# A change to a kernel

A Trainium2 kernel in raw Bass. Each change is traced through the code before it is run; then its result is given, and at the end why.

## The inputs

From the reference program:

~~~python
kernel_name = 'mk_adj_preln_d2_adj_r2_8a39d0'
~~~

The reference program's inputs, by name, type and shape:

~~~text
x: float32 [32, 256, 256]
adj: int32 [32, 256, 256]
L0_gnn_attn_w: float32 [3, 512]
L0_gnn_attn_b: float32 [3]
L0_gnn_W1: float32 [3, 256, 1024]
L0_gnn_b1: float32 [3, 1024]
L0_gnn_W2: float32 [3, 1024, 256]
L0_gnn_b2: float32 [3, 256]
L0_gnn_g1: float32 [3, 256]
L0_gnn_beta1: float32 [3, 256]
L0_gnn_g2: float32 [3, 256]
L0_gnn_beta2: float32 [3, 256]
L1_gnn_W: float32 [256, 256]
L1_gnn_a: float32 [512, 1]
~~~

## The kernel

This version passes the check below.

~~~python
import concourse.bass as bass
from concourse import mybir
from contextlib import ExitStack
def gnn_adjacency_kernel(nc, x, adj, vectors, attn_b, w1, b1, w2, w_out, a_out, neg_mask, out):
    F32 = mybir.dt.float32
    F32R = mybir.dt.float32r
    BF16 = mybir.dt.bfloat16
    I32 = mybir.dt.int32
    ALU = mybir.AluOpType
    ACT = mybir.ActivationFunctionType
    AX = mybir.AxisListType
    P = 128
    BATCH, N, D = x.shape
    LAYERS, HIDDEN = w1.shape[0], w1.shape[2]
    GRAPHS = 2
    GROUPS = BATCH // GRAPHS
    NB = N // P
    KB = D // P
    TILES = GRAPHS * NB
    FB = HIDDEN // P
    TOK = TILES * P
    UNITS = LAYERS * GROUPS
    EPS = 1e-5
    SLOPE = 0.2
    TOP = 16
    DMA = 16
    VEC = ("w_src", "w_dst", "gamma1", "beta1", "b2", "gamma2", "beta2")
    NV = len(VEC)
    x_rows = x.rearrange("b n d -> (b n) d")
    adj_rows = adj.rearrange("b n d -> (b n) d")
    out_rows = out.rearrange("b n d -> (b n) d")
    def dram_group(rows, g):
        return rows[bass.ds(g * TOK, TOK), :].rearrange("(c p) d -> p c d", p=P)
    ctx = ExitStack()
    with ctx:
        def sb(name, shape, dt):
            return ctx.enter_context(nc.sbuf_tensor(name, shape, dt))
        def sem(name):
            return ctx.enter_context(nc.semaphore(name))
        state = sb("state", [P, GROUPS, TILES, D], F32)
        w1_hi = sb("w1_hi", [P, KB, HIDDEN], F32R)
        w1_lo = sb("w1_lo", [P, KB, HIDDEN], F32R)
        w2_hi = sb("w2_hi", [P, FB, D], F32R)
        w2_lo = sb("w2_lo", [P, FB, D], F32R)
        w_raw = sb("w_raw", [P, 2, 1024], F32)
        vec = sb("vec", [P, LAYERS, NV, D], F32)
        mask = sb("mask", [P, 2, TILES, N], BF16)
        prob = sb("prob", [P, TILES, N], F32)
        x_hi = sb("x_hi", [P, TILES, D], F32R)
        x_lo = sb("x_lo", [P, TILES, D], F32R)
        pt_hi = sb("pt_hi", [P, GRAPHS, NB, N], F32R)
        pt_lo = sb("pt_lo", [P, GRAPHS, NB, N], F32R)
        h = sb("h", [P, TILES, D], F32)
        h_bias = sb("h_bias", [P, 2, TILES, D], F32)
        ht_hi = sb("ht_hi", [P, KB, TOK], F32R)
        ht_lo = sb("ht_lo", [P, KB, TOK], F32R)
        g_raw = sb("g_raw", [P, 2, TOK], F32)
        gt_hi = sb("gt_hi", [P, FB, TOK], F32R)
        gt_lo = sb("gt_lo", [P, FB, TOK], F32R)
        ident = sb("ident", [P, P], F32)
        ident_r = sb("ident_r", [P, P], F32R)
        neg_diag = sb("neg_diag", [P, P], BF16)
        b1_col = sb("b1_col", [P, LAYERS * FB], F32)
        ab_col = sb("ab_col", [P, LAYERS], F32)
        src_dst = sb("src_dst", [P, 2, TILES], F32)
        src_b = sb("src_b", [P, TILES], F32)
        dst_hi = sb("dst_hi", [P, TILES], F32R)
        dst_lo = sb("dst_lo", [P, TILES], F32R)
        neg_max = sb("neg_max", [P, TILES], F32)
        row_sum = sb("row_sum", [P, TILES], F32)
        row_inv = sb("row_inv", [P, TILES], F32)
        neg_inv = sb("neg_inv", [P, TILES], F32)
        stats = sb("stats", [P, TILES, 6], F32)
        mean_var = sb("mean_var", [P, TILES, 2], F32)
        var_eps = sb("var_eps", [P, TILES], F32)
        rstd = sb("rstd", [P, TILES], F32)
        minus_half = sb("minus_half", [P, TILES], F32)
        top8 = sb("top8", [P, TILES, 8], F32)
        next8 = sb("next8", [P, TILES, 8], F32)
        mask_dram = nc.dram_tensor("mask_store", [GROUPS, P, TILES * N], BF16, kind="Internal").ap()
        z_ps = ctx.enter_context(nc.psum_tensor("z_ps", [P, 2, TOK], F32))
        y_ps = ctx.enter_context(nc.psum_tensor("y_ps", [P, TILES, D], F32))
        s_ps = ctx.enter_context(nc.psum_tensor("s_ps", [P, TILES, D], F32))
        t_ps = ctx.enter_context(nc.psum_tensor("t_ps", [P, 2, TOK], F32))
        wh_hi = [gt_hi[:, 2 * i:2 * i + 2, :].rearrange("p f (c d) -> p (f c) d", d=D)
                 for i in range(2)]
        wh_lo = [gt_lo[:, 2 * i:2 * i + 2, :].rearrange("p f (c d) -> p (f c) d", d=D)
                 for i in range(2)]
        elu = [vec[:, 1 + i, 0:TILES, :] for i in range(2)]
        wh_unused = vec[:, 0, 2:2 + TILES, :].bitcast(BF16).rearrange("p c (s n) -> p c s n", s=2)
        agg_ps = z_ps[:, :, :].rearrange("p b (c d) -> p (b c) d", d=D)
        wo_hi, wo_lo = w1_hi[:, 0, :], w1_lo[:, 0, :]
        const_loaded = sem("const_loaded")
        const_set = sem("const_set")
        ident_set = sem("ident_set")
        x_loaded = [sem(f"x_loaded{i}") for i in range(2)]
        adj_loaded = [sem(f"adj_loaded{i}") for i in range(2)]
        adj_eye = sem("adj_eye")
        mask_made = sem("mask_made")
        mask_stored = sem("mask_stored")
        in_normed = sem("in_normed")
        x_ready = sem("x_ready")
        w_loaded = [sem(f"w_loaded{i}") for i in range(2)]
        w_hi_done = sem("w_hi_done")
        w_split = sem("w_split")
        mask_loaded = sem("mask_loaded")
        node_scores = sem("node_scores")
        src_done = sem("src_done")
        dst_hi_done = sem("dst_hi_done")
        dst_done = sem("dst_done")
        x_hi_done = sem("x_hi_done")
        x_split = sem("x_split")
        scores_done = sem("scores_done")
        edges_done = sem("edges_done")
        leaky_done = sem("leaky_done")
        max_done = sem("max_done")
        exp_done = sem("exp_done")
        inv_done = sem("inv_done")
        neg_inv_done = sem("neg_inv_done")
        pt_done = sem("pt_done")
        pt_hi_done = sem("pt_hi_done")
        pt_split = sem("pt_split")
        agg_done = sem("agg_done")
        res1_done = sem("res1_done")
        stats_done = sem("stats_done")
        aggr_done = sem("aggr_done")
        eps_done = sem("eps_done")
        rstd_done = sem("rstd_done")
        norm1_done = sem("norm1_done")
        gamma1_done = sem("gamma1_done")
        h_done = sem("h_done")
        h_bias_done = sem("h_bias_done")
        ht_done = sem("ht_done")
        ht_hi_done = sem("ht_hi_done")
        ht_split = sem("ht_split")
        z_done = sem("z_done")
        g_done = sem("g_done")
        g_hi_done = sem("g_hi_done")
        g_split = sem("g_split")
        y_done = sem("y_done")
        res2_done = sem("res2_done")
        norm2_done = sem("norm2_done")
        gamma2_done = sem("gamma2_done")
        xin_loaded = [sem(f"xin_loaded{i}") for i in range(2)]
        adj2_loaded = [sem(f"adj2_loaded{i}") for i in range(2)]
        wo_loaded = sem("wo_loaded")
        wo_hi_done = sem("wo_hi_done")
        wo_split = sem("wo_split")
        x1_done = sem("x1_done")
        norm3_done = sem("norm3_done")
        mask3_done = sem("mask3_done")
        wh_done = sem("wh_done")
        wh_hi_done = sem("wh_hi_done")
        top8_done = sem("top8_done")
        replaced = sem("replaced")
        next8_done = sem("next8_done")
        kept_done = sem("kept_done")
        neg_part = sem("neg_part")
        pos_part = sem("pos_part")
        elu_exp = sem("elu_exp")
        elu_done = sem("elu_done")
        out_ready = sem("out_ready")
        out_stored = [sem(f"out_stored{i}") for i in range(2)]
        block = ctx.enter_context(nc.Block())
        def final_steps(eng, step):
            step(0, 0)
            with eng.Fori(0, GROUPS // 2 - 1) as i:
                step(2 * i + 1, 1)
                step(2 * i + 2, 0)
            step(GROUPS - 1, 1)
        def wait_alone(eng, semaphore, count):
            eng.wait_ge(semaphore, count)
            eng.nop(nofuse=True)
        CHUNKS = 4
        NORMS_IN = GROUPS
        def norm1_index(u):
            return NORMS_IN + (0 if isinstance(u, int) and u == 0 else 2 * u - 1)
        def norm2_index(t):
            last = isinstance(t, int) and t == UNITS - 1
            return NORMS_IN + 2 * t + (1 if last else 2)
        def norm3_index(d):
            return NORMS_IN + 2 * UNITS + d
        def weight_chunk(hi, k):
            w1_part, w2_part = (w1_hi, w2_hi) if hi else (w1_lo, w2_lo)
            if k < 2:
                return w1_part[:, k, :]
            return w2_part[:, (k - 2) * 4:(k - 1) * 4, :].rearrange("p f d -> p (f d)")
        @block.sync
        def _(sp):
            sp.dma_start(ident[:, :], neg_mask[:, 0:P]).then_inc(const_loaded, DMA)
            sp.dma_start(g_raw[:, 0, 0:P], neg_mask[:, P:2 * P]).then_inc(const_loaded, DMA)
            sp.dma_start(b1_col[:, :], b1).then_inc(const_loaded, DMA)
            sp.dma_start(ab_col[:, :], attn_b.partition_broadcast(P)).then_inc(const_loaded, DMA)
            sp.dma_start(vec[:, :, :, :].rearrange("p l v d -> p (l v d)"),
                         vectors.partition_broadcast(P)).then_inc(const_loaded, DMA)
            def load_group(g, slot):
                sp.dma_start(state[:, bass.ds(g, 1), :, :].rearrange("p g c d -> p (g c) d"),
                             dram_group(x_rows, g)).then_inc(x_loaded[slot], DMA)
                sp.dma_start(h_bias[:, slot, :, :].bitcast(I32),
                             dram_group(adj_rows, g)).then_inc(adj_loaded[slot], DMA)
            def store_mask(g, slot):
                wait_alone(sp, mask_made, g + 1)
                sp.dma_start(mask_dram[bass.ds(g, 1), :, :].rearrange("g p n -> (g p) n"),
                             mask[:, slot, :, :].rearrange("p c n -> p (c n)")
                             ).then_inc(mask_stored, DMA)
                wait_alone(sp, mask_stored, DMA * (g + 1))
            load_group(0, 0)
            load_group(1, 1)
            with sp.Fori(0, GROUPS // 2 - 1) as i:
                for slot in range(2):
                    g = 2 * i + slot
                    store_mask(g, slot)
                    load_group(g + 2, slot)
            for slot in range(2):
                store_mask(GROUPS - 2 + slot, slot)
            def load_mask(u):
                slot = u % 2
                g = u % GROUPS
                if not (isinstance(u, int) and u == 0):
                    wait_alone(sp, mask_loaded, DMA * u)
                if not (isinstance(u, int) and u < 2):
                    wait_alone(sp, scores_done, u - 1)
                sp.dma_start(mask[:, bass.ds(slot, 1), :, :].rearrange("p s c n -> p (s c n)"),
                             mask_dram[bass.ds(g, 1), :, :].rearrange("g p n -> (g p) n")
                             ).then_inc(mask_loaded, DMA)
            def load_weights(l, k):
                if k < 2:
                    src = w1[bass.ds(l, 1), k * P:(k + 1) * P, :].rearrange("l p n -> (l p) n")
                    dst = w_raw[:, k % 2, :]
                else:
                    f0 = (k - 2) * 4
                    src = w2[bass.ds(l, 1), f0 * P:(f0 + 4) * P, :].rearrange(
                        "l (f p) d -> p (l f) d", p=P)
                    dst = w_raw[:, k % 2, :].rearrange("p (f d) -> p f d", f=4)
                if not (isinstance(l, int) and l == 0 and k < 2):
                    wait_alone(sp, w_split, CHUNKS * l + k - 1)
                sp.dma_start(dst, src).then_inc(w_loaded[k % 2], DMA)
            def layer_loads(l, units):
                load_weights(l, 2)
                load_weights(l, 3)
                with sp.Fori(0, units) as g:
                    load_mask(l * GROUPS + g + 3)
            load_mask(0)
            load_mask(1)
            load_weights(0, 0)
            load_weights(0, 1)
            load_mask(2)
            with sp.Fori(0, LAYERS - 1) as l:
                layer_loads(l, GROUPS)
                load_weights(l + 1, 0)
                load_weights(l + 1, 1)
            layer_loads(LAYERS - 1, GROUPS - 3)
            wait_alone(sp, g_split, FB * UNITS)
            sp.dma_start(g_raw[:, 0, :].rearrange("p (k d) -> p k d", k=KB),
                         w_out.rearrange("(k p) d -> p k d", p=P)).then_inc(wo_loaded, DMA)
            wait_alone(sp, x_ready, GROUPS + UNITS)
            sp.dma_start(vec[:, 0, 0:2, :].rearrange("p v d -> p (v d)"),
                         a_out.partition_broadcast(P)).then_inc(wo_loaded, DMA)
            def load_again(d, slot):
                if isinstance(d, int) and d < 2:
                    wait_alone(sp, w_split, CHUNKS * LAYERS)
                    wait_alone(sp, res2_done, 2 * UNITS)
                else:
                    wait_alone(sp, x1_done, d - 1)
                    wait_alone(sp, mask3_done, d - 1)
                sp.dma_start(w_raw[:, slot, :].rearrange("p (c d) -> p c d", c=TILES),
                             dram_group(x_rows, d)).then_inc(xin_loaded[slot], DMA)
                sp.dma_start(h_bias[:, slot, :, :].bitcast(I32),
                             dram_group(adj_rows, d)).then_inc(adj2_loaded[slot], DMA)
            def store_out(d, slot):
                wait_alone(sp, out_ready, d + 1)
                sp.dma_start(dram_group(out_rows, d),
                             state[:, bass.ds(d, 1), :, :].rearrange("p g c d -> p (g c) d")
                             ).then_inc(out_stored[slot], DMA)
            load_again(0, 0)
            load_again(1, 1)
            load_again(2, 0)
            with sp.Fori(0, GROUPS // 2 - 2) as i:
                for slot in range(2):
                    store_out(2 * i + slot, slot)
                    load_again(2 * i + slot + 3, 1 - slot)
            store_out(GROUPS - 4, 0)
            load_again(GROUPS - 1, 1)
            for d in range(GROUPS - 3, GROUPS):
                store_out(d, d % 2)
            for slot in range(2):
                sp.wait_ge(out_stored[slot], DMA * (GROUPS // 2))
        @block.gpsimd
        def _(pool):
            nc.gpsimd.memset(minus_half[:, :], -0.5).then_inc(const_set, 1)
            pool.wait_ge(const_set, 1)
            def root(n):
                wait_alone(pool, aggr_done, n + 1)
                nc.gpsimd.tensor_scalar(var_eps[:, :], mean_var[:, :, 1], EPS, None, ALU.add
                                        ).then_inc(eps_done, 1)
                wait_alone(pool, eps_done, n + 1)
                nc.gpsimd.tensor_tensor(rstd[:, :], var_eps[:, :], minus_half[:, :], ALU.pow
                                        ).then_inc(rstd_done, 1)
            def row(l, name, tiles=TILES):
                return vec[:, bass.ds(l, 1), VEC.index(name), :].to_broadcast([P, tiles, D])
            def unit_state(u):
                return state[:, bass.ds(u % GROUPS, 1), :, :].rearrange("p g c d -> p (g c) d")
            def attend(u):
                wait_alone(pool, x_ready, u + 1)
                if not (isinstance(u, int) and u == 0):
                    wait_alone(pool, agg_done, u)
                nc.gpsimd.tensor_copy(x_hi[:, :, :], unit_state(u)).then_inc(x_hi_done, 1)
            def gather_scale(l, u):
                root(norm1_index(u))
                wait_alone(pool, norm1_done, u + 1)
                nc.gpsimd.tensor_tensor(h[:, :, :], h[:, :, :], row(l, "gamma1"), ALU.mult
                                        ).then_inc(gamma1_done, 1)
                wait_alone(pool, gamma1_done, u + 1)
                nc.gpsimd.tensor_tensor(h[:, :, :], h[:, :, :], row(l, "beta1"), ALU.add
                                        ).then_inc(h_done, 1)
            def gather_bias(l, u):
                wait_alone(pool, h_done, u + 1)
                nc.gpsimd.tensor_tensor(
                    h_bias[:, bass.ds(u % 2, 1), :, :].rearrange("p s c d -> p (s c) d"),
                    h[:, :, :], row(l, "b2"), ALU.add).then_inc(h_bias_done, 1)
            def feed_scale(l, t):
                root(norm2_index(t))
                wait_alone(pool, norm2_done, t + 1)
                nc.gpsimd.tensor_tensor(unit_state(t), unit_state(t), row(l, "gamma2"), ALU.mult
                                        ).then_inc(gamma2_done, 1)
                wait_alone(pool, gamma2_done, t + 1)
                nc.gpsimd.tensor_tensor(unit_state(t), unit_state(t), row(l, "beta2"), ALU.add
                                        ).then_inc(x_ready, 1)
            def step(l, t, l_next=None, l_after=None):
                if l_next is not None:
                    gather_scale(l_next, t + 1)
                if l_after is not None:
                    attend(t + 2)
                if l_next is not None:
                    gather_bias(l_next, t + 1)
                feed_scale(l, t)
            with pool.Fori(0, GROUPS) as g:
                root(g)
            attend(0)
            gather_scale(0, 0)
            gather_bias(0, 0)
            attend(1)
            with pool.Fori(0, LAYERS - 1) as l:
                with pool.Fori(0, GROUPS) as g:
                    t = l * GROUPS + g
                    step(l, t, (t + 1) // GROUPS, (t + 2) // GROUPS)
            last, t0 = LAYERS - 1, (LAYERS - 1) * GROUPS
            with pool.Fori(0, GROUPS - 2) as g:
                step(last, t0 + g, last, last)
            step(last, UNITS - 2, last)
            step(last, UNITS - 1)
            def add_input(d, slot, k):
                wait_alone(pool, xin_loaded[slot], DMA * (k + 1))
                nc.gpsimd.tensor_tensor(unit_state(d), unit_state(d),
                                        w_raw[:, slot, :].rearrange("p (c d) -> p c d", c=TILES),
                                        ALU.add).then_inc(x1_done, 1)
            def final_mask(d, slot, k):
                wait_alone(pool, adj2_loaded[slot], DMA * (k + 1))
                wait_alone(pool, scores_done, UNITS + d - 1)
                nc.gpsimd.tensor_scalar(mask[:, slot, :, :], h_bias[:, slot, :, :].bitcast(I32),
                                        0.0, 1.0, ALU.is_gt, ALU.subtract).then_inc(mask3_done, 1)
            def add_result(d, slot):
                wait_alone(pool, elu_done, d + 1)
                nc.gpsimd.tensor_tensor(unit_state(d), unit_state(d), elu[slot], ALU.add
                                        ).then_inc(out_ready, 1)
            def final_step(k, p):
                last = isinstance(k, int) and k == GROUPS - 1
                if not last:
                    root(norm3_index(k + 1))
                    final_mask(k + 1, 1 - p, (k + 1) // 2)
                if not (isinstance(k, int) and k == 0):
                    add_result(k - 1, 1 - p)
                if not (isinstance(k, int) and k + 2 >= GROUPS):
                    add_input(k + 2, p, (k + 2) // 2)
            add_input(0, 0, 0)
            root(norm3_index(0))
            final_mask(0, 0, 0)
            add_input(1, 1, 0)
            final_step(0, 0)
            with pool.Fori(0, GROUPS // 2 - 2) as i:
                final_step(2 * i + 1, 1)
                final_step(2 * i + 2, 0)
            final_step(GROUPS - 3, 1)
            final_step(GROUPS - 2, 0)
            final_step(GROUPS - 1, 1)
            add_result(GROUPS - 1, 1)
        @block.scalar
        def _(act):
            def unit_state(u):
                return state[:, bass.ds(u % GROUPS, 1), :, :].rearrange("p g c d -> p (g c d)")
            with act.Fori(0, GROUPS) as g:
                act.wait_ge(in_normed, g + 1)
                nc.scalar.activation(unit_state(g), unit_state(g), ACT.Relu).then_inc(x_ready, 1)
            def edge_scores(u):
                act.wait_ge(scores_done, u + 1)
                act.wait_ge(src_done, u + 1)
                if not (isinstance(u, int) and u == 0):
                    act.wait_ge(pt_done, u)
                for c in range(TILES):
                    ins = nc.scalar.activation(prob[:, c, :], s_ps[:, c, :], ACT.Identity,
                                               bias=src_b[:, c:c + 1])
                ins.then_inc(edges_done, 1)
            def exps(u):
                act.wait_ge(max_done, u + 1)
                for c in range(TILES):
                    ins = nc.scalar.activation(prob[:, c, :], prob[:, c, :], ACT.Exp,
                                               bias=neg_max[:, c:c + 1],
                                               accum_out=row_sum[:, c:c + 1])
                ins.then_inc(exp_done, 1)
            def transposed_hi(u):
                if not (isinstance(u, int) and u == 0):
                    act.wait_ge(agg_done, u)
                act.wait_ge(pt_done, u + 1)
                for b in range(GRAPHS):
                    nc.scalar.activation(pt_hi[:, b, :, :].rearrange("p j i -> p (j i)"),
                                         t_ps[:, b, :], ACT.Copy).then_inc(pt_hi_done, 1)
            def h_hi(v, func=ACT.Copy, base=0):
                if not base:
                    if not (isinstance(v, int) and v == 0):
                        act.wait_ge(z_done, FB * v)
                act.wait_ge(ht_done, v + base + 1)
                for k in range(KB):
                    nc.scalar.activation(ht_hi[:, k, :], t_ps[:, k, :], func).then_inc(ht_hi_done, 1)
            def gelu(l, t, f):
                act.wait_ge(z_done, FB * t + f + 1)
                if f >= 2:
                    act.wait_ge(g_split, FB * t + f - 1)
                nc.scalar.activation(g_raw[:, f % 2, :], z_ps[:, f % 2, :], ACT.Gelu,
                                     bias=b1_col[:, bass.ds(l * FB + f, 1)]).then_inc(g_done, 1)
                act.wait_ge(g_done, FB * t + f + 1)
                nc.scalar.activation(gt_hi[:, f, :], g_raw[:, f % 2, :], ACT.Copy
                                     ).then_inc(g_hi_done, 1)
            def split_weights(l):
                for k in range(CHUNKS):
                    act.wait_ge(w_loaded[k % 2], DMA * (2 * l + k // 2 + 1))
                    nc.scalar.activation(weight_chunk(True, k), w_raw[:, k % 2, :], ACT.Copy
                                         ).then_inc(w_hi_done, 1)
            def step(l, t, gathers=True, attends=True):
                for f in range(FB):
                    if f == 2 and gathers:
                        transposed_hi(t + 1)
                    gelu(l, t, f)
                if attends:
                    edge_scores(t + 2)
                    exps(t + 2)
                if gathers:
                    h_hi(t + 1)
            edge_scores(0)
            exps(0)
            transposed_hi(0)
            h_hi(0)
            edge_scores(1)
            exps(1)
            with act.Fori(0, LAYERS - 1) as l:
                split_weights(l)
                with act.Fori(0, GROUPS) as g:
                    step(l, l * GROUPS + g)
            last, t0 = LAYERS - 1, (LAYERS - 1) * GROUPS
            split_weights(last)
            with act.Fori(0, GROUPS - 2) as g:
                step(last, t0 + g)
            step(last, UNITS - 2, attends=False)
            step(last, UNITS - 1, gathers=False, attends=False)
            act.wait_ge(wo_loaded, 2 * DMA)
            nc.scalar.activation(wo_hi[:, 0:KB * D], g_raw[:, 0, :], ACT.Copy
                                 ).then_inc(wo_hi_done, 1)
            def project_hi(d, p):
                for b in range(2):
                    act.wait_ge(wh_done, 2 * d + b + 1)
                    nc.scalar.activation(wh_hi[p][:, 2 * b:2 * b + 2, :],
                                         y_ps[:, 2 * b:2 * b + 2, :], ACT.Copy
                                         ).then_inc(wh_hi_done, 1)
            def elu_parts(d, p):
                act.wait_ge(agg_done, UNITS + d + 1)
                act.wait_ge(neg_inv_done, d + 1)
                if not (isinstance(d, int) and d < 2):
                    act.wait_ge(out_ready, d - 1)
                for c in range(TILES):
                    nc.scalar.activation(elu[p][:, c, :], agg_ps[:, c, :], ACT.Relu,
                                         scale=neg_inv[:, c:c + 1]).then_inc(neg_part, 1)
                for c in range(TILES):
                    ins = nc.scalar.activation(agg_ps[:, c, :], agg_ps[:, c, :], ACT.Relu,
                                               scale=row_inv[:, c:c + 1])
                ins.then_inc(pos_part, 1)
                act.wait_ge(neg_part, TILES * (d + 1))
                nc.scalar.activation(elu[p], elu[p], ACT.Exp, scale=-1.0).then_inc(elu_exp, 1)
            def final_step(k, p):
                exps(UNITS + k)
                if not (isinstance(k, int) and k == GROUPS - 1):
                    h_hi(k + 1, ACT.Relu, UNITS)
                    project_hi(k + 1, 1 - p)
                transposed_hi(UNITS + k)
                if not (isinstance(k, int) and k == GROUPS - 1):
                    edge_scores(UNITS + k + 1)
                elu_parts(k, p)
            h_hi(0, ACT.Relu, UNITS)
            project_hi(0, 0)
            edge_scores(UNITS)
            final_steps(act, final_step)
        @block.tensor
        def _(pe):
            def split_product(out_ap, pairs, first=True, last=True):
                for n, (l_hi, l_lo, r_hi, r_lo) in enumerate(pairs):
                    nc.tensor.matmul(out_ap, l_hi, r_hi, start=(first and n == 0), stop=False)
                    nc.tensor.matmul(out_ap, l_hi, r_lo, start=False, stop=False)
                    ins = nc.tensor.matmul(out_ap, l_lo, r_hi, start=False,
                                           stop=(last and n == len(pairs) - 1))
                return ins
            def scores(u, slot=None):
                if slot is None:
                    pe.wait_ge(mask_loaded, DMA * (u + 1))
                    slot = u % 2
                pe.wait_ge(dst_done, u + 1)
                for c in range(TILES):
                    first = c // NB * NB
                    nc.tensor.matmul(s_ps[:, c, :], neg_diag[:, :],
                                     mask[:, bass.ds(slot, 1), c, :].rearrange("p s n -> p (s n)"),
                                     start=True, stop=False)
                    for j in range(NB):
                        cols = s_ps[:, c, j * P:(j + 1) * P]
                        for part in (dst_hi, dst_lo):
                            ins = nc.tensor.matmul(
                                cols, part[:, first + j:first + j + 1].to_broadcast([P, P]),
                                ident_r[:, :], start=False,
                                stop=(part is dst_lo and j == NB - 1))
                ins.then_inc(scores_done, 1)
            def transpose_prob(u, ready):
                pe.wait_ge(ready[0], ready[1])
                for b in range(GRAPHS):
                    for j in range(NB):
                        for i in range(NB):
                            at = j * N + i * P
                            ins = nc.tensor.transpose(t_ps[:, b, at:at + P],
                                                      prob[:, b * NB + i, j * P:(j + 1) * P],
                                                      ident[:, :])
                ins.then_inc(pt_done, 1)
            def aggregate(u, to=s_ps, feat_hi=x_hi, feat_lo=x_lo):
                pe.wait_ge(pt_split, GRAPHS * (u + 1))
                pe.wait_ge(x_split, u + 1)
                for b in range(GRAPHS):
                    for i in range(NB):
                        at = slice(i * P, (i + 1) * P)
                        ins = split_product(to[:, b * NB + i, :],
                                            [(pt_hi[:, b, j, at], pt_lo[:, b, j, at],
                                              feat_hi[:, b * NB + j, :], feat_lo[:, b * NB + j, :])
                                             for j in range(NB)])
                ins.then_inc(agg_done, 1)
            def transpose_h(ready):
                pe.wait_ge(ready[0], ready[1])
                for k in range(KB):
                    for c in range(TILES):
                        ins = nc.tensor.transpose(t_ps[:, k, c * P:(c + 1) * P],
                                                  h[:, c, k * P:(k + 1) * P], ident[:, :])
                ins.then_inc(ht_done, 1)
            def expand(t, f):
                if f == 0:
                    pe.wait_ge(ht_split, KB * (t + 1))
                if f >= 2:
                    pe.wait_ge(g_done, FB * t + f - 1)
                at = slice(f * P, (f + 1) * P)
                split_product(z_ps[:, f % 2, :],
                              [(w1_hi[:, k, at], w1_lo[:, k, at], ht_hi[:, k, :], ht_lo[:, k, :])
                               for k in range(KB)]).then_inc(z_done, 1)
            def contract(t, c):
                at = slice(c * P, (c + 1) * P)
                for f in range(FB):
                    if c == 0:
                        pe.wait_ge(g_split, FB * t + f + 1)
                    pairs = [(gt_hi[:, f, at], gt_lo[:, f, at], w2_hi[:, f, :], w2_lo[:, f, :])]
                    ins = split_product(y_ps[:, c, :], pairs, f == 0, f == FB - 1)
                if c % 2:
                    ins.then_inc(y_done, 1)
            def step(t, gathers=True, attends=True):
                for f in range(FB):
                    if f == 2 and gathers:
                        transpose_prob(t + 1, (exp_done, t + 2))
                    if f == 4 and gathers:
                        aggregate(t + 1)
                    expand(t, f)
                if attends:
                    pe.wait_ge(res1_done, t + 2)
                    scores(t + 2)
                contract(t, 0)
                contract(t, 1)
                contract(t, 2)
                if gathers:
                    transpose_h((h_done, t + 2))
                contract(t, 3)
            pe.wait_ge(ident_set, 3)
            scores(0)
            transpose_prob(0, (exp_done, 1))
            aggregate(0)
            pe.wait_ge(pt_split, GRAPHS)
            transpose_h((h_done, 1))
            pe.wait_ge(res1_done, 1)
            scores(1)
            with pe.Fori(0, LAYERS - 1) as l:
                wait_alone(pe, w_split, CHUNKS * (l + 1))
                with pe.Fori(0, GROUPS) as g:
                    step(l * GROUPS + g)
            t0 = (LAYERS - 1) * GROUPS
            pe.wait_ge(w_split, CHUNKS * LAYERS)
            with pe.Fori(0, GROUPS - 2) as g:
                step(t0 + g)
            step(UNITS - 2, attends=False)
            step(UNITS - 1, gathers=False, attends=False)
            def project(d):
                pe.wait_ge(ht_split, KB * (UNITS + d + 1))
                if not (isinstance(d, int) and d == 0):
                    pe.wait_ge(dst_done, UNITS + d)
                    pe.wait_ge(x_split, UNITS + d)
                for c in range(TILES):
                    at = slice(c * P, (c + 1) * P)
                    ins = split_product(y_ps[:, c, :],
                                        [(ht_hi[:, k, at], ht_lo[:, k, at],
                                          wo_hi[:, k * D:(k + 1) * D],
                                          wo_lo[:, k * D:(k + 1) * D]) for k in range(KB)])
                    if c % 2:
                        ins.then_inc(wh_done, 1)
            def final_scores(d, p):
                pe.wait_ge(mask3_done, d + 1)
                scores(UNITS + d, p)
            def final_step(k, p):
                more = not (isinstance(k, int) and k == GROUPS - 1)
                if more:
                    pe.wait_ge(pt_split, GRAPHS * (UNITS + k))
                    transpose_h((norm3_done, k + 2))
                    project(k + 1)
                    pe.wait_ge(ht_split, KB * (UNITS + k + 2))
                transpose_prob(UNITS + k, (kept_done, k + 1))
                if more:
                    final_scores(k + 1, 1 - p)
                aggregate(UNITS + k, agg_ps, wh_hi[p], wh_lo[p])
            pe.wait_ge(wo_split, 1)
            transpose_h((norm3_done, 1))
            project(0)
            final_scores(0, 0)
            final_steps(pe, final_step)
        @block.vector
        def _(dve):
            def unit_state(u):
                return state[:, bass.ds(u % GROUPS, 1), :, :].rearrange("p g c d -> p (g c) d")
            def tile_state(u, c):
                return state[:, bass.ds(u % GROUPS, 1), c, :].rearrange("p g d -> p (g d)")
            def moments(n, rows):
                for c in range(TILES):
                    ins = nc.vector.bn_stats(stats[:, c, :], rows(c))
                ins.then_inc(stats_done, 1)
                wait_alone(dve, stats_done, n + 1)
                for c in range(TILES):
                    ins = nc.vector.bn_aggr(mean_var[:, c, :], stats[:, c, :])
                ins.then_inc(aggr_done, 1)
            def normalise(n, rows, to, done):
                dve.wait_ge(rstd_done, n + 1)
                for c in range(TILES):
                    ins = nc.vector.tensor_scalar(to(c), rows(c), mean_var[:, c, 0:1],
                                                  rstd[:, c:c + 1], ALU.subtract, ALU.mult)
                ins.then_inc(done, 1)
            dve.wait_ge(const_loaded, 5 * DMA)
            nc.vector.tensor_copy(ident_r[:, :], ident[:, :]).then_inc(ident_set, 1)
            nc.vector.tensor_copy(neg_diag[:, :], g_raw[:, 0, 0:P]).then_inc(ident_set, 2)
            def enter(g, slot, k):
                dve.wait_ge(adj_loaded[slot], DMA * (k + 1))
                edges = h_bias[:, slot, :, :].bitcast(I32)
                for i in range(NB):
                    own = edges[:, i:TILES:NB, i * P:(i + 1) * P]
                    ins = nc.vector.tensor_tensor(own, own, ident[:, :].unsqueeze(1).to_broadcast(
                        [P, GRAPHS, P]), ALU.add)
                ins.then_inc(adj_eye, 1)
                wait_alone(dve, x_loaded[slot], DMA * (k + 1))
                for c in range(TILES):
                    ins = nc.vector.bn_stats(stats[:, c, :], tile_state(g, c))
                ins.then_inc(stats_done, 1)
                wait_alone(dve, stats_done, g + 1)
                for c in range(TILES):
                    ins = nc.vector.bn_aggr(mean_var[:, c, :], stats[:, c, :])
                ins.then_inc(aggr_done, 1)
                dve.wait_ge(adj_eye, g + 1)
                nc.vector.tensor_scalar(mask[:, slot, :, :], edges, 0.0, 1.0, ALU.is_gt,
                                        ALU.subtract).then_inc(mask_made, 1)
                normalise(g, lambda c: tile_state(g, c), lambda c: tile_state(g, c), in_normed)
            with dve.Fori(0, GROUPS // 2) as k:
                for slot in range(2):
                    enter(2 * k + slot, slot, k)
            prob_unused = prob[:, :, :].bitcast(BF16).rearrange("p c (s n) -> p c s n", s=2)
            def node_products(rows, s, w, unused=prob_unused):
                for c in range(TILES):
                    ins = nc.vector.scalar_tensor_tensor(
                        unused[:, c, s, :], rows(c), 1.0, w, ALU.mult, ALU.mult,
                        accum_out=src_dst[:, s, c:c + 1])
                return ins
            def node_scores_end(u, ins, bias):
                ins.then_inc(node_scores, 1)
                dve.wait_ge(node_scores, u + 1)
                nc.vector.tensor_copy(dst_hi[:, :], src_dst[:, 1, :]).then_inc(dst_hi_done, 1)
                if bias is None:
                    nc.vector.tensor_copy(src_b[:, :], src_dst[:, 0, :]).then_inc(src_done, 1)
                else:
                    nc.vector.tensor_scalar(src_b[:, :], src_dst[:, 0, :], bias, None, ALU.add
                                            ).then_inc(src_done, 1)
                dve.wait_ge(dst_hi_done, u + 1)
                nc.vector.tensor_tensor(dst_lo[:, :], src_dst[:, 1, :], dst_hi[:, :].bitcast(F32),
                                        ALU.subtract).then_inc(dst_done, 1)
            def layer_row(l, name):
                return vec[:, bass.ds(l, 1), VEC.index(name), :].rearrange("p l d -> p (l d)")
            def source_scores(l, u):
                dve.wait_ge(x_ready, u + 1)
                if not (isinstance(u, int) and u == 0):
                    dve.wait_ge(pt_done, u)
                node_products(lambda c: tile_state(u, c), 0, layer_row(l, "w_src"))
            def target_scores(l, u):
                ins = node_products(lambda c: tile_state(u, c), 1, layer_row(l, "w_dst"))
                node_scores_end(u, ins, ab_col[:, bass.ds(l, 1)])
            def x_low(u):
                dve.wait_ge(x_hi_done, u + 1)
                nc.vector.tensor_tensor(x_lo[:, :, :], unit_state(u), x_hi[:, :, :].bitcast(F32),
                                        ALU.subtract).then_inc(x_split, 1)
            def row_max(u):
                dve.wait_ge(edges_done, u + 1)
                nc.vector.scalar_tensor_tensor(prob[:, :, :], prob[:, :, :], SLOPE, prob[:, :, :],
                                               ALU.mult, ALU.max).then_inc(leaky_done, 1)
                dve.wait_ge(leaky_done, u + 1)
                nc.vector.tensor_reduce(neg_max[:, :], prob[:, :, :], AX.X, ALU.max, negate=True
                                        ).then_inc(max_done, 1)
            def transposed_low(u):
                for b in range(GRAPHS):
                    dve.wait_ge(pt_hi_done, GRAPHS * u + b + 1)
                    nc.vector.tensor_tensor(
                        pt_lo[:, b, :, :].rearrange("p j i -> p (j i)"), t_ps[:, b, :],
                        pt_hi[:, b, :, :].rearrange("p j i -> p (j i)").bitcast(F32),
                        ALU.subtract).then_inc(pt_split, 1)
            def invert(u):
                dve.wait_ge(exp_done, u + 1)
                nc.vector.reciprocal(row_inv[:, :], row_sum[:, :]).then_inc(inv_done, 1)
            def residual1(u):
                dve.wait_ge(agg_done, u + 1)
                dve.wait_ge(inv_done, u + 1)
                if not (isinstance(u, int) and u == 0):
                    dve.wait_ge(h_bias_done, u)
                    dve.wait_ge(ht_done, u)
                for c in range(TILES):
                    ins = nc.vector.scalar_tensor_tensor(h[:, c, :], s_ps[:, c, :],
                                                         row_inv[:, c:c + 1], tile_state(u, c),
                                                         ALU.mult, ALU.add)
                ins.then_inc(res1_done, 1)
            def norm1_moments(u):
                wait_alone(dve, res1_done, u + 1)
                moments(norm1_index(u), lambda c: h[:, c, :])
            def norm1(u):
                normalise(norm1_index(u), lambda c: h[:, c, :], lambda c: h[:, c, :], norm1_done)
            def h_low(v):
                for k in range(KB):
                    dve.wait_ge(ht_hi_done, KB * v + k + 1)
                    nc.vector.tensor_tensor(ht_lo[:, k, :], t_ps[:, k, :],
                                            ht_hi[:, k, :].bitcast(F32), ALU.subtract
                                            ).then_inc(ht_split, 1)
            def feed_low(t, f):
                dve.wait_ge(g_hi_done, FB * t + f + 1)
                nc.vector.tensor_tensor(gt_lo[:, f, :], g_raw[:, f % 2, :],
                                        gt_hi[:, f, :].bitcast(F32), ALU.subtract
                                        ).then_inc(g_split, 1)
            def residual2(t, b):
                dve.wait_ge(y_done, 2 * t + b + 1)
                dve.wait_ge(h_bias_done, t + 1)
                rows = state[:, bass.ds(t % GROUPS, 1), 2 * b:2 * b + 2, :].rearrange(
                    "p g c d -> p (g c) d")
                hb = h_bias[:, bass.ds(t % 2, 1), 2 * b:2 * b + 2, :].rearrange(
                    "p s c d -> p (s c) d")
                nc.vector.tensor_tensor(rows, y_ps[:, 2 * b:2 * b + 2, :], hb, ALU.add
                                        ).then_inc(res2_done, 1)
            def norm2_moments(t):
                wait_alone(dve, res2_done, 2 * (t + 1))
                moments(norm2_index(t), lambda c: tile_state(t, c))
            def norm2(t):
                normalise(norm2_index(t), lambda c: tile_state(t, c), lambda c: tile_state(t, c),
                          norm2_done)
            def split_weights(l):
                for k in range(CHUNKS):
                    dve.wait_ge(w_hi_done, CHUNKS * l + k + 1)
                    nc.vector.tensor_tensor(weight_chunk(False, k), w_raw[:, k % 2, :],
                                            weight_chunk(True, k).bitcast(F32), ALU.subtract
                                            ).then_inc(w_split, 1)
            def step(t, gathers=True, l_after=None):
                for f in range(FB):
                    if gathers:
                        if f == 2:
                            transposed_low(t + 1)
                            invert(t + 1)
                        if f == 5:
                            residual1(t + 1)
                        if f == 6:
                            norm1_moments(t + 1)
                    if l_after is not None:
                        if f == 3:
                            source_scores(l_after, t + 2)
                        if f == 4:
                            target_scores(l_after, t + 2)
                    feed_low(t, f)
                if gathers:
                    norm1(t + 1)
                if l_after is not None:
                    row_max(t + 2)
                residual2(t, 0)
                if gathers:
                    h_low(t + 1)
                residual2(t, 1)
                norm2_moments(t)
                if l_after is not None:
                    x_low(t + 2)
                norm2(t)
            def attend(u):
                source_scores(0, u)
                target_scores(0, u)
                row_max(u)
                x_low(u)
            attend(0)
            transposed_low(0)
            invert(0)
            residual1(0)
            norm1_moments(0)
            norm1(0)
            h_low(0)
            attend(1)
            with dve.Fori(0, LAYERS - 1) as l:
                split_weights(l)
                with dve.Fori(0, GROUPS) as g:
                    t = l * GROUPS + g
                    step(t, l_after=(t + 2) // GROUPS)
            last, t0 = LAYERS - 1, (LAYERS - 1) * GROUPS
            split_weights(last)
            with dve.Fori(0, GROUPS - 2) as g:
                step(t0 + g, l_after=last)
            step(UNITS - 2)
            step(UNITS - 1, gathers=False)
            dve.wait_ge(wo_hi_done, 1)
            nc.vector.tensor_tensor(wo_lo[:, 0:KB * D], g_raw[:, 0, :],
                                    wo_hi[:, 0:KB * D].bitcast(F32), ALU.subtract
                                    ).then_inc(wo_split, 1)
            def norm3_moments(d):
                wait_alone(dve, x1_done, d + 1)
                moments(norm3_index(d), lambda c: tile_state(d, c))
            def norm3(d):
                dve.wait_ge(ht_done, UNITS + d)
                normalise(norm3_index(d), lambda c: tile_state(d, c), lambda c: h[:, c, :],
                          norm3_done)
            def relu_low(d):
                for k in range(KB):
                    dve.wait_ge(ht_hi_done, KB * (UNITS + d) + k + 1)
                    nc.vector.scalar_tensor_tensor(ht_lo[:, k, :], t_ps[:, k, :], 0.0,
                                                   ht_hi[:, k, :].bitcast(F32), ALU.max,
                                                   ALU.subtract).then_inc(ht_split, 1)
            def project_low(d, p):
                for b in range(2):
                    dve.wait_ge(wh_hi_done, 2 * d + b + 1)
                    ins = nc.vector.tensor_tensor(
                        wh_lo[p][:, 2 * b:2 * b + 2, :], y_ps[:, 2 * b:2 * b + 2, :],
                        wh_hi[p][:, 2 * b:2 * b + 2, :].bitcast(F32), ALU.subtract)
                ins.then_inc(x_split, 1)
            def top_eight(d):
                for c in range(TILES):
                    ins = nc.vector.max(top8[:, c, :], prob[:, c, :])
                ins.then_inc(top8_done, 1)
                wait_alone(dve, top8_done, d + 1)
                for c in range(TILES):
                    ins = nc.vector.match_replace(rest[:, c, :], top8[:, c, :], prob[:, c, :], -1.0)
                ins.then_inc(replaced, 1)
            def keep_top(d):
                wait_alone(dve, replaced, d + 1)
                for c in range(TILES):
                    ins = nc.vector.max(next8[:, c, :], rest[:, c, :])
                ins.then_inc(next8_done, 1)
                dve.wait_ge(next8_done, d + 1)
                kth = TOP - 8 - 1
                for c in range(TILES):
                    ins = nc.vector.scalar_tensor_tensor(prob[:, c, :], prob[:, c, :],
                                                         next8[:, c, kth:kth + 1], prob[:, c, :],
                                                         ALU.is_ge, ALU.mult)
                ins.then_inc(kept_done, 1)
            def join_parts(d, p):
                dve.wait_ge(pos_part, d + 1)
                dve.wait_ge(elu_exp, d + 1)
                for b in range(2):
                    at = slice(2 * b, 2 * b + 2)
                    ins = nc.vector.scalar_tensor_tensor(elu[p][:, at, :], elu[p][:, at, :], -1.0,
                                                         agg_ps[:, at, :], ALU.add, ALU.add)
                ins.then_inc(elu_done, 1)
            def project_scores(d):
                dve.wait_ge(wh_done, 2 * d + 2)
                node_products(lambda c: y_ps[:, c, :], 0, vec[:, 0, 0, :], wh_unused)
                ins = node_products(lambda c: y_ps[:, c, :], 1, vec[:, 0, 1, :], wh_unused)
                node_scores_end(UNITS + d, ins, None)
            rest = g_raw[:, :, :].rearrange("p s (c n) -> p (s c) n", n=N)
            dve.wait_ge(wo_loaded, 2 * DMA)
            norm3_moments(0)
            norm3(0)
            relu_low(0)
            project_low(0, 0)
            project_scores(0)
            def final_step(k, p):
                u = UNITS + k
                more = not (isinstance(k, int) and k == GROUPS - 1)
                if more:
                    norm3_moments(k + 1)
                row_max(u)
                if not (isinstance(k, int) and k == 0):
                    join_parts(k - 1, 1 - p)
                if more:
                    norm3(k + 1)
                invert(u)
                dve.wait_ge(inv_done, u + 1)
                nc.vector.tensor_scalar(neg_inv[:, :], row_inv[:, :], -1.0, None, ALU.mult
                                        ).then_inc(neg_inv_done, 1)
                top_eight(k)
                if more:
                    relu_low(k + 1)
                keep_top(k)
                if more:
                    project_low(k + 1, 1 - p)
                    project_scores(k + 1)
                transposed_low(u)
            final_steps(dve, final_step)
            join_parts(GROUPS - 1, 1)
def kernel(**inputs):
    import numpy as np
    import concourse.bacc as bacc
    from concourse import mybir as mb
    from concourse.bass_utils import run_bass_kernel_spmd
    get = {k: np.ascontiguousarray(v) for k, v in inputs.items()}
    layers, d2 = get["L0_gnn_attn_w"].shape
    d = d2 // 2
    w = get["L0_gnn_attn_w"]
    vectors = np.stack([w[:, :d], w[:, d:], get["L0_gnn_g1"], get["L0_gnn_beta1"], get["L0_gnn_b2"],
                        get["L0_gnn_g2"], get["L0_gnn_beta2"]], axis=1).reshape(-1)
    b1 = get["L0_gnn_b1"]
    b1_cols = b1.reshape(layers, -1, 128).transpose(2, 0, 1).reshape(128, -1)
    eye = np.eye(128, dtype=np.float32)
    arrays = {
        "x": get["x"], "adj": get["adj"], "vectors": vectors, "attn_b": get["L0_gnn_attn_b"],
        "w1": get["L0_gnn_W1"], "b1": b1_cols, "w2": get["L0_gnn_W2"], "w_out": get["L1_gnn_W"],
        "a_out": get["L1_gnn_a"].reshape(-1),
        "diagonals": np.concatenate([eye, eye * np.float32(9e15)], axis=1),
    }
    nc = bacc.Bacc("TRN2", target_bir_lowering=False, num_devices=1)
    arrays = {f"in_{k}": np.ascontiguousarray(v) for k, v in arrays.items()}
    args = [nc.dram_tensor(k, a.shape, mb.dt.from_np(a.dtype), kind="ExternalInput").ap()
            for k, a in arrays.items()]
    out = nc.dram_tensor("out_x", get["x"].shape, mb.dt.float32, kind="ExternalOutput").ap()
    gnn_adjacency_kernel(nc, *args, out)
    r = run_bass_kernel_spmd(nc, [arrays], core_ids=[0])
    return r.results[0]["out_x"]
~~~

## The check

Each version is built for the chip and then run in the instruction-level simulator with its race detector on. The run must end, and the outputs must be finite and agree with the reference within bounds. A version can fail by a data race, a semaphore race, a deadlock, NaN or inf, wrong values, a read of memory that it has not written, or a refusal by the build. The simulator fills memory that was never written with NaN and refuses most reads of bytes that still belong to an earlier tile. The race detector takes semaphore waits and drains, with what follows from them, as order. Queue order serves between TensorE's matmuls and transposes, except in the row-tile case below; on another engine it does not order a compute instruction's write after an earlier compute instruction's read, whatever the distance. It also counts as data races, when nothing orders them, two engines on one PSUM bank and 32-partition quadrant, reads included; two matmuls from different row tiles of one tiling mode into one bank and quadrant; and two Pool instructions in which different Q7 cores both read or both write the same 16 partitions, the cores being counted from each operand's start partition. A wait on an engine's compute instruction covers its earlier compute instructions. Most reads of SBUF or PSUM bytes last written under another tensor's name are refused, padding included.

## Change 1, to the kernel above

~~~diff
--- before.py
+++ after.py
@@ -473,8 +473,6 @@
             def elu_parts(d, p):
                 act.wait_ge(agg_done, UNITS + d + 1)
                 act.wait_ge(neg_inv_done, d + 1)
-                if not (isinstance(d, int) and d < 2):
-                    act.wait_ge(out_ready, d - 1)
                 for c in range(TILES):
                     nc.scalar.activation(elu[p][:, c, :], agg_ps[:, c, :], ACT.Relu,
                                          scale=neg_inv[:, c:c + 1]).then_inc(neg_part, 1)
@@ -485,18 +483,23 @@
                 act.wait_ge(neg_part, TILES * (d + 1))
                 nc.scalar.activation(elu[p], elu[p], ACT.Exp, scale=-1.0).then_inc(elu_exp, 1)
             def final_step(k, p):
+                more = not (isinstance(k, int) and k == GROUPS - 1)
                 exps(UNITS + k)
-                if not (isinstance(k, int) and k == GROUPS - 1):
+                if more:
                     h_hi(k + 1, ACT.Relu, UNITS)
+                if not (isinstance(k, int) and k == 0):
+                    elu_parts(k - 1, 1 - p)
+                if more:
                     project_hi(k + 1, 1 - p)
                 transposed_hi(UNITS + k)
-                if not (isinstance(k, int) and k == GROUPS - 1):
+                if more:
                     edge_scores(UNITS + k + 1)
-                elu_parts(k, p)
             h_hi(0, ACT.Relu, UNITS)
             project_hi(0, 0)
             edge_scores(UNITS)
             final_steps(act, final_step)
+            act.wait_ge(out_ready, GROUPS - 2)
+            elu_parts(GROUPS - 1, 1)
         @block.tensor
         def _(pe):
             def split_product(out_ap, pairs, first=True, last=True):
@@ -857,6 +860,7 @@
                         wh_hi[p][:, 2 * b:2 * b + 2, :].bitcast(F32), ALU.subtract)
                 ins.then_inc(x_split, 1)
             def top_eight(d):
+                wait_alone(dve, exp_done, UNITS + d + 1)
                 for c in range(TILES):
                     ins = nc.vector.max(top8[:, c, :], prob[:, c, :])
                 ins.then_inc(top8_done, 1)
@@ -902,17 +906,17 @@
                 if more:
                     norm3_moments(k + 1)
                 row_max(u)
+                if more:
+                    norm3(k + 1)
+                top_eight(k)
+                if more:
+                    relu_low(k + 1)
                 if not (isinstance(k, int) and k == 0):
                     join_parts(k - 1, 1 - p)
-                if more:
-                    norm3(k + 1)
                 invert(u)
                 dve.wait_ge(inv_done, u + 1)
                 nc.vector.tensor_scalar(neg_inv[:, :], row_inv[:, :], -1.0, None, ALU.mult
                                         ).then_inc(neg_inv_done, 1)
-                top_eight(k)
-                if more:
-                    relu_low(k + 1)
                 keep_top(k)
                 if more:
                     project_low(k + 1, 1 - p)
~~~

### Trace

**1. Inventory.**
- ACT `elu_parts`: loses `act.wait_ge(out_ready, d - 1)`, which guarded `elu[p]`.
- ACT `final_step(k,p)`: `elu_parts(k-1,1-p)` now sits between `h_hi(k+1)` and `project_hi(k+1)`; the call `elu_parts(k,p)` is gone. It touches `agg_ps` (the two banks of `z_ps`), `elu`, `row_inv`, `neg_inv`.
- ACT tail: `wait_ge(out_ready, GROUPS - 2)`, then `elu_parts(GROUPS-1,1)`.
- DVE `top_eight`: gains `wait_alone(dve, exp_done, UNITS + d + 1)`.
- DVE `final_step`: `norm3`, `top_eight`, `relu_low` now precede `join_parts(k-1)`, `invert`, `neg_inv`. Touches `h`, `top8`, `g_raw` as `rest`, `t_ps`, `ht_lo`.

**2. Who now protects `elu[slot]`?** `elu_parts(d)` overwrites the slot that Pool's `add_result(d-2)` read. With d = k-1, `add_result(k-3)` must have ended. ACT first runs `exps(UNITS+k)`, which waits `max_done >= UNITS+k+1`. On DVE, that `row_max` follows `norm3_moments(k+1)`, which waits `x1_done >= k+2`. That increment is `add_input(k+1)` in Pool step k-1, after `add_result(k-2)` in the same step.
Trip k=3 (d=2, slot 0): `add_result(0)` is in Pool step 1, ahead of `add_input(3)`, which raises `x1_done` to 4; DVE step 2 waited on 4 already.
Middle k: even `add_result(k-2)` is covered.
Last k=GROUPS-1: there is no `norm3_moments`, and `add_result(GROUPS-4)` is needed. DVE step GROUPS-2 waited for `x1_done` = GROUPS, from `add_input(GROUPS-1)` in Pool step GROUPS-3, right after `add_result(GROUPS-4)`. Covered.
Tail, d=GROUPS-1: `add_result(GROUPS-3)` is needed, and `out_ready >= GROUPS-2` names exactly it. The removed wait is replaced everywhere.

**3. Do slot and index still agree?** The loop gives `step(2i+1,1)`: `elu_parts(2i,0)`; `step(2i+2,0)`: `elu_parts(2i+1,1)`. The final `step(GROUPS-1,1)` gives `elu_parts(GROUPS-2,0)`, then the tail gives odd GROUPS-1 in slot 1. `join_parts` and `add_result` use the same slots. Each d runs once, so `neg_part`, `pos_part` and `elu_exp` counts stay TILES*(d+1), d+1, d+1, in order.

**4. Could `row_inv` or `neg_inv` be overwritten before the late `elu_parts(k-1)` reads them?** This is the real danger of delaying it. DVE's `invert(k)` now stands after `join_parts(k-1)`, which waits `pos_part >= k` and `elu_exp >= k`. `pos_part` is raised by the last activation reading `row_inv`, and the negative parts reading `neg_inv` precede it on ACT. So both readers ended before `invert(k)` and the `neg_inv` write. For k=0 there is no earlier elu. The first read, `elu_parts(0)` at step 1, waits `neg_inv_done >= 1`, and that instruction followed an `inv_done` wait. DVE's own earlier read of `row_inv` is covered through `neg_inv_done` to ACT to `pos_part`.

**5. Does `row_sum` survive the later `invert`?** `exps(k+1)` rewrites it only after `max_done` of row k+1, and that `row_max` comes after `invert(k)`, whose completion DVE waited as `inv_done`. It is safe.

**6. `top_eight` ahead of `invert`.** It reads `prob` after the exponentials. The old protection was `invert`'s `exp_done` wait; the new `exp_done >= UNITS+k+1` does the same job. Its writes: `top8` follows the previous `match_replace`, waited as `replaced`; `rest` follows the previous `max` into `next8`, waited as `next8_done`. `keep_top(k)` overwrites `prob` in place after waiting `replaced`, which covers both readers. `neg_max` is rewritten by `row_max(k+1)` after the `exp_done` wait of step k.

**7. `agg_ps` (z_ps) banks.** The PSUM rules of the Trainium skill make any two engines on one bank and quadrant a collision, reads included. PE writes in `aggregate(k-1)`; ACT waits `agg_done >= UNITS+k`; DVE's join waits `pos_part` and `elu_exp`. The next writer, `aggregate(k)`, waits `pt_split >= GRAPHS*(UNITS+k+1)`, raised by `transposed_low(k)` after `join_parts(k-1)` on DVE. Nobody overlaps. Inside `elu_parts` the instructions keep their order and spacing: an ACT positive part rewrites a tile that a negative part read four instructions before; that pair is not altered by the diff.

**8. `t_ps` and `y_ps`.** `transpose_h(k+1)` waits `pt_split` of k-1. `h_hi(k+1)` waits `ht_done`, and `relu_low` waits `ht_hi_done` per bank. `transpose_prob(k)` follows PE's `ht_split >= KB*(UNITS+k+2)`. For `y_ps`, `project_hi` still waits `wh_done` per bank and `project_low` waits `wh_hi_done`. `wh_hi[1-p]` was last read by `aggregate(k-1)`, earlier on PE than the `project(k+1)` that raised `wh_done`. Moving the elu between them adds delay only.

**9. Is there a cycle?** Walk step k.
- DVE: `norm3_moments(k+1)` needs `add_input(k+1)`, from Pool step k-1, which needs `join_parts(k-2)`, DVE step k-1. Available.
- `row_max(k)` needs `edge_scores(k)` from ACT step k-1.
- `norm3(k+1)` needs `root(k+1)`, first in Pool step k.
- `top_eight(k)` needs `exps(k)`, first in ACT step k, which needs only `max_done`.
- `relu_low(k+1)` needs ACT `h_hi(k+1)`, which needs `transpose_h` on PE, which needs `norm3_done >= k+2`, already past on DVE.
- `join_parts(k-1)` needs ACT `elu_parts(k-1)`, directly after `h_hi`, needing `agg_done` and `neg_inv_done` of step k-1.
- `keep_top(k)` releases `transpose_prob(k)` and then ACT `transposed_hi(k)`; `project_hi` needs `project(k+1)`, released by `relu_low`.
- PE `final_scores(k+1)` needs `mask3_done >= k+2`, which Pool issues before its blocking `add_result(k-1)`, and `dst_done` from `project_scores(k+1)`, past on DVE before `transposed_low`.

No arrow points backward. SP: `load_again(k+2)` follows `store_out(k-1)`, needing `add_result(k-1)`, before `add_input(k+2)` on Pool.

**10. The ends.** At k=0 ACT skips elu and DVE skips join. At k=GROUPS-1 DVE joins GROUPS-2, giving `out_ready` GROUPS-1, and finishes with `transposed_low`. PE's last `aggregate` lets tail `elu_parts` run. Its preceding `out_ready >= GROUPS-2` needs `join_parts(GROUPS-3)` in DVE step GROUPS-2: reachable. The final join follows.

**11. `mean_var`, `stats`, `h`.** `moments(k+2)` rewrites `mean_var` in step k+1; the normalise reads ended via `norm3_done`, PE, ACT, and the `ht_hi_done` wait in `relu_low(k+1)`. `norm3` writes `h` after `ht_done >= UNITS+k+1`. `elu` lies in `vec` layers 1 and 2, whose earlier Pool readers precede the first `x1_done`.

**12. Weighing.** No new operand or space appears. The riskiest access is ACT's write of `elu[slot]` without its own wait; `norm3_moments`' `x1_done` wait, carried by `max_done`, closes it. Next is `invert` against the late elu, closed by the `pos_part` wait in `join_parts`. The forecast is a pass.

Verdict before the run: it passes the check (chance of passing: 90 in 100).

### Result

The version passed the check.

## Why change 1 passed

A near version failed with a data race:

~~~text
RaceCondition: Single-core race (core 0)
WRITE(vec) without proper synchronization with prior op READ(vec) which is Pool instruction #611, but this WRITE is only synchronized with Pool instructions through #610.
Prior Instruction I-829 :  PL TensorTensor out=[dt.float32@state_set+13312:[[16384, 128], [1, 1024]]] in=[dt.float32@state_set+13312:[[16384, 128], [1, 1024]], dt.float32@vec_set+3584:[[5376, 128], [1, 1024]]] op=AluOpType.add  update:S[out_ready]++1
[cut]
~~~

From that version to this one:

~~~diff
--- before.py
+++ after.py
@@ -499,4 +499,5 @@
             edge_scores(UNITS)
             final_steps(act, final_step)
+            act.wait_ge(out_ready, GROUPS - 2)
             elu_parts(GROUPS - 1, 1)
         @block.tensor
~~~

The easiest place to break was the tail `elu_parts(GROUPS - 1, 1)`. It overwrites `elu[1]`, which Pool's `add_result(GROUPS - 3, 1)` reads. Inside the loop the deleted wait is replaced indirectly: `exps` waits for `max_done`, and the `row_max` behind it follows `norm3_moments(k + 1)`, whose `x1_done` comes from an `add_input` issued after the needed `add_result`. That chain stops at `add_input(GROUPS - 1)`, in Pool's step GROUPS-3, before `add_result(GROUPS - 3)`. The tail therefore needs `act.wait_ge(out_ready, GROUPS - 2)`.

The near version lacks only that line. Its message names the pair's Pool side: an add updating `out_ready`, reading `vec_set+3584` and writing `state_set+13312`. Rows of 16384 and 1024 per group give 16 groups, and 13312 = 13 x 1024 is group GROUPS-3. The 5376-element row over 7 vectors of 256 gives three layers, so 3584 is layer 2, `elu[1]`. The unordered write is likely the tail's first Relu. Synchronisation through #610 but not #611 fits `final_mask(GROUPS - 1, ...)` standing just before that add (likely).

The deciding rule comes from the check and the message: a write needs a semaphore order after an earlier read on another engine.

The delayed reads of `row_inv` and `neg_inv` hold because `join_parts` waits for `pos_part` and `elu_exp` before `invert`.

The trace in hindsight. The forecast was right. Step 2 decided it: it walked the lost wait through the first, middle and last trips and found that the tail needs `add_result(GROUPS-3)`, for which `out_ready >= GROUPS-2` "names exactly it"; the near version's message confirms that pair. Step 4 closes the other real risk. Step 12 ranks the loop's indirect order first, though the run shows the tail wait to be the line that could not go. Step 7 leaves the positive part's overwrite of `agg_ps` after the negative part's read at "not altered by the diff", which serves for this check because the kernel above passed with the same pair; the pass again shows only that the checker accepts it. It also settles step 9: no deadlock in the simulator. The chip: not run.

To carry over. When a pipelined stage is moved one trip later and its buffer-reuse wait is dropped, recheck the peeled tail separately: an order borrowed from the next trip's work, here `x1_done` through `max_done`, ends where that work ends.
